# A change to a kernel

A Trainium2 kernel in raw Bass for eight cores. Each change is traced through the code before it is run; then its result is given, and at the end why.

## The inputs

From the reference program:

~~~python
kernel_name = 'mk_hybrid_d1_jaxref_r4_1393a5'
~~~

The reference program's inputs, by name, type and shape, before any split over the cores:

~~~text
L0_attn_a_hidden_states: float32 [16, 1024, 256]
L0_attn_a_Wq: float32 [256, 256]
L0_attn_a_bq: float32 [256]
L0_attn_a_Wk: float32 [256, 256]
L0_attn_a_bk: float32 [256]
L0_attn_a_Wv: float32 [256, 256]
L0_attn_a_bv: float32 [256]
L0_attn_a_Wo: float32 [256, 256]
L0_attn_a_bo: float32 [256]
L0_attn_a_gru_const: float32 [1, 16, 1, 1]
L0_attn_a_gru_W: float32 [8, 16]
L0_attn_a_gru_b: float32 [8]
L0_attn_a_rel_embed: float32 [80, 16]
L0_attn_b_Wqa: float32 [256, 64]
L0_attn_b_Wqb: float32 [64, 256]
L0_attn_b_Wkva: float32 [256, 32]
L0_attn_b_Wkvb: float32 [32, 128]
L0_attn_b_Wout: float32 [256, 256]
L0_attn_b_bout: float32 [256]
L0_ffn_rhs: float32 [256, 256]
~~~

## The kernel

This version passes the check below. Parts that the changes do not touch are left out, as marked.

~~~python
from contextlib import ExitStack
import numpy as np
import concourse.bass as bass
from concourse import mybir
ALU = mybir.AluOpType
ACT = mybir.ActivationFunctionType
F32 = mybir.dt.float32
BF16 = mybir.dt.bfloat16
AX_X = mybir.AxisListType.X
CORES = 8
P = 128
N = 1024
E = 256
H = 16
D = 16
NT = N // P
KE = E // P
G = 4
HG = H // G
VW = 32
VS = D + 1
BANK = 512
BUCKETS = 80
EXACT = 20
SATURATED = 179
BEFORE = SATURATED - 1
NEAR = 2 * BEFORE + P
REACH = BEFORE + P + 2
OFFSET = REACH - BEFORE
RELW = 2 * REACH + 1
STRIP = 16
# ... lines 32 to 37 left out
EVEN_ROWS = 4 * D
COPY_ROW = K_FAR
K_ODD = COPY_ROW + D
SETS = 3
# ... lines 42 to 49 left out
    half = BUCKETS // 2
# ... lines 51 to 57 left out
        lo = P * j if causal else 0
# ... lines 59 to 62 left out
def max_units():
    units = []
    for i in range(NT):
        end = P * (i + 1)
        for half in range((end + BANK - 1) // BANK):
            lo, hi = half * BANK, min(end, (half + 1) * BANK)
# ... lines 69 to 75 left out
        lo = end
    return segments
def build_kernel(nc, a, out):
    B = a["x"].shape[0]
# ... lines 80 to 96 left out
    with ExitStack() as life:
        def keep(name, shape, dt):
            return life.enter_context(nc.sbuf_tensor(name, shape, dt))
# ... lines 100 to 105 left out
        with ExitStack() as first:
            gall = first.enter_context(nc.sbuf_tensor("gall", [P, B, NT, H], F32))
            tabs = first.enter_context(nc.sbuf_tensor("tabs", [P, H, NEAR], F32))
            tabsb = first.enter_context(nc.sbuf_tensor("tabsb", [P, H, NEAR + 2], BF16))
            tables_in = [[life.enter_context(nc.semaphore(f"{name}_in{hg}")) for hg in range(HG)]
                         for name in ("bf16_tables", "tables")]
            v1 = first.enter_context(nc.sbuf_tensor("values", [P, B, NT, H, VS], F32))
            first_group = (first.enter_context(nc.sbuf_tensor("first_queries", [K_ODD, G, N], BF16)),
                           first.enter_context(nc.sbuf_tensor("first_keys", [K_FAR, G, N], BF16)),
                           life.enter_context(nc.semaphore("first_group_in")),
                           first.enter_context(nc.sbuf_tensor("first_differences", [P, G, N // 2], BF16)))
# ... lines 117 to 121 left out
        early_group = (keep("early_queries", [SH_ROW + 3, G, N], BF16), keep("early_keys", [SH_ROW + 3, 1, N], BF16),
                       life.enter_context(nc.semaphore("early_group_in")))
# ... lines 124 to 155 left out
def front_a(nc, a, ident, identb, eps, qw, rs, tabs, tabsb, skew, far_rows, rs_row, gall, q1, k1, kd1, g1, gate1, vt, B, shared,
# ... lines 157 to 180 left out
    with nc.cleanup_on_exit(), ExitStack() as ctx:
        def sb(name, shape, dt):
            return ctx.enter_context(nc.sbuf_tensor(name, shape, dt))
        def sem(name):
            return nc.alloc_semaphore("fa_" + name)
# ... lines 186 to 232 left out
        vg = [m[:, :, :].rearrange("p k n -> p (k n)").rearrange("p (t c) -> p t c", c=BANK) for m in (tp, qp)]
        VG = NT // 2
        gtp = tp[:, 1, 0:BANK].bitcast(BF16)
        gate_tp = tp[0:H, :, BANK:]
# ... lines 237 to 286 left out
        with nc.Block() as block:
            @block.sync
            def _(sp):
# ... lines 290 to 293 left out
                def store_strips():
                    sp.wait_ge(s_rows, ROW_COPIES)
                    strip = skew[1].rearrange("h (r w) -> h r w", w=RELW)
                    sp.dma_start(strip, row_f32[:].unsqueeze(1).to_broadcast([H, STRIP, RELW])).then_inc(s_strip, 16)
                    sp.wait_ge(s_pairs, 2)
                    strip = skew[0].rearrange("h (r w) -> h r w", w=RELW)
                    for parity, row in enumerate(row_pairs):
                        sp.dma_start(strip[:, parity::2, :],
                                     row[:].unsqueeze(1).to_broadcast([H, STRIP // 2, RELW])).then_inc(s_strip, 16)
                def load_first_group():
                    queries, keys, landed, differences = first_group
# ... lines 305 to 309 left out
                    for slot in range(6):
                        rows = slice(slot * D, (slot + 1) * D)
# ... lines 312 to 315 left out
                    for row, part in ((EVEN_ROWS, 0), (EVEN_ROWS + D, 0), (COPY_ROW, 1)):
                        sp.dma_start(differences[row:row + D], drows[part]).then_inc(landed, 16)
                    for rows, dst in ((0, queries), (1, keys)):
                        sp.dma_start(dst[SH_ROW:SH_ROW + 3],
                                     shared.rows01[:, rows:rows + 1].to_broadcast([3, G, N])).then_inc(landed, 16)
# ... lines 321 to 372 left out
            def _(pool):
# ... lines 374 to 393 left out
                def gate_steps(b):
# ... lines 395 to 397 left out
                    pool.tensor_tensor(z[:, 0], gsig[:, :, 1, :], gc[:].unsqueeze(1).to_broadcast([P, NT, H]),
# ... lines 399 to 414 left out
                    pool.tensor_copy(gs[:, :, 1::3, :],
                                     gs[:, :, 0:1, :].to_broadcast([P, NT, 2, H])).then_inc(s_gp, 1)
# ... lines 417 to 430 left out
            def _(v):
# ... lines 432 to 474 left out
                def table_differences():
                    v.wait_ge(s_rows, ROW_COPIES)
                    for parity, row in enumerate(row_pairs):
                        last = row_plain[:, parity:RELW - 1 + parity].rearrange("h (c k) -> h c k", k=2)
                        place = row[:, parity:RELW - 1 + parity].rearrange("h (c k) -> h c k", k=2)
                        v.tensor_tensor(place[:, :, 1], last[:, :, 1], last[:, :, 0], ALU.subtract).then_inc(s_pairs, 1)
# ... lines 481 to 507 left out
                def copy_v(b, half):
# ... lines 509 to 511 left out
                    v.tensor_tensor(vt[:, b, half * VG:(half + 1) * VG, :, 0:D],
                                    vg[half][:, :, 0:E].rearrange("p t (h d) -> p t h d", h=H),
                                    bv[:].rearrange("p (h d) -> p h d", h=H).unsqueeze(1).to_broadcast([P, VG, H, D]),
# ... lines 515 to 551 left out
            def _(act):
                def deviation(n):
# ... lines 554 to 556 left out
                    act.activation(sd[:], mv[:, :, 1], ACT.Sqrt, bias=eps[:, 0:1]).then_inc(s_sd, 1)
# ... lines 558 to 560 left out
                def gate_exp(b):
                    act.wait_ge(s_wp, WP_ALL)
                    for half in (1, 0):
                        act.wait_ge(s_v, 2 * b + 2 - half)
                        for g in range(2):
                            i = act.activation(gexp[:, half * VG:(half + 1) * VG, g, :],
                                               vg[half][:, :, E + g * H:E + (g + 1) * H], ACT.Exp,
                                               bias=gb_neg[:, g:g + 1], scale=-1.0)
                        i.then_inc(s_ge, 1)
                def high_part(b, j):
# ... lines 571 to 576 left out
                    act.activation(full[:, j % 2, :], qp[:, j % 2, :], ACT.Identity, bias=bqk[:, w, j % KE:j % KE + 1],
# ... lines 578 to 588 left out
                last = a["rel_embed"][BUCKETS // 2 - 1:BUCKETS // 2, :]
                for dst, src in ((rel[:], a["rel_embed"]), (rel_last[:], last.broadcast_to([BUCKETS, H])),
# ... lines 591 to 613 left out
            def _(pe):
                def table_rows():
                    pe.wait_ge(s_tv, TAB_REL)
                    for way in range(2):
                        for lo, hi in cut([], 0, RELW):
                            i = pe.matmul(rows_ps[:, way, lo:hi], rel[:], onehot[:, way, lo:hi], start=True, stop=True)
# ... lines 620 to 629 left out
                def project_v_gates(b):
# ... lines 631 to 636 left out
                    for half in (1, 0):
                        for t in range(VG):
                            at = (half * VG + t) * P
                            for k in range(KE):
                                i = pe.matmul(vg[half][:, t, 0:E + 2 * H], hT[:, k, at:at + P], wvg[:, k, :],
                                              start=(k == 0), stop=(k == KE - 1))
                        i.then_inc(s_v, 1)
                def project_qk(b, j):
# ... lines 645 to 647 left out
                    for c in range(2):
                        for k in range(KE):
                            i = pe.matmul(qp[:, j % 2, c * BANK:(c + 1) * BANK], wqk[:, w, k, m * P:(m + 1) * P],
                                          hT[:, k, c * BANK:(c + 1) * BANK], start=(k == 0), stop=(k == KE - 1))
# ... lines 652 to 659 left out
                def turn_gates(b):
                    pe.wait_ge(s_gp, GATE * (b + 1))
                    pe.wait_ge(s_vt, 2 * (b + 1))
                    for t in range(NT):
                        pe.transpose(gate_tp[:, t * P // BANK, t * P % BANK:t * P % BANK + P], z[:, 3, t, :], ident[:])
# ... lines 665 to 679 left out
def attend(nc, tag, B, life, ident, identb, q, k, values, o, inverse, shared, early, pending, far=None, selectors=None):
    causal = far is None
# ... lines 682 to 684 left out
    with ExitStack() as ctx:
        def sb(name, shape, dt):
            return ctx.enter_context(nc.sbuf_tensor(tag + name, shape, dt))
        def sem(name):
            return ctx.enter_context(nc.semaphore(tag + name))
        prob = sb("prob", [P, 2, G, N], F32)
        QA = [early[0] if n == 0 else sb(f"QA{n}", [K0 if causal else K_ODD, G, N], BF16) for n in range(SETS)]
        KA = [early[1] if n == 0 else sb(f"KA{n}", [KT, KG, N], BF16) for n in range(SETS)]
        if not causal:
            DA = [early[3] if n == 0 else sb(f"DA{n}", [P, G, N // 2], BF16) for n in range(SETS)]
            above = sb("above", [P, 2, N // 2], F32)
        OS, rows01, maskb = shared.out, shared.rows01, shared.maskb
# ... lines 697 to 704 left out
        if not causal:
            kd, g1, gate, far_rows, gall, tabs, tabsb, (bf16_tables_in, f32_tables_in) = far
            table_landed = 16 * P // STRIP
            gates = sb("gates", [P, G, N], F32)
            near = sb("near", [P, 2, NEAR], F32)
            DGB = shared.item[:].rearrange("p k n -> p (k n)").bitcast(BF16).rearrange("p (t g c) -> p t g c", t=NT, g=G)
# ... lines 711 to 717 stand in the diff
        s_select = None if causal else sem("selectors_bf16")
        s_masked = sem("later_keys_cleared") if causal else None
        s_zero = None if causal else sem("difference_rows_cleared")
        s_diff = None if causal else sem("odd_less_even_ready")
        s_above = None if causal else sem("odd_above_even")
        s_ld = [sem(f"group_in{n}") for n in range(SETS)]
# ... lines 724 to 726 left out
        PV_0 = 2
        s_pv = sem("key_block_summed")
        s_max_mm = sem("max_scores_ready")
        MAX_0 = 2
        s_max = sem("max_done")
        s_m = sem("max_parts")
        M_STEPS = 6 if causal else 5
        s_mt = sem("max_transposed")
# ... lines 735 to 741 stand in the diff
        s_den = life.enter_context(nc.semaphore(tag + "sums_in"))
        s_item = life.enter_context(nc.semaphore(tag + "first_item_in"))
        s_inv = life.enter_context(nc.semaphore(tag + "inverse_steps"))
        I_0 = 3 * 16
        s_i = life.enter_context(nc.semaphore(tag + "inverses_stored"))
        PROD_0 = 1
# ... lines 748 to 752 left out
        FIRST_BANKS = 8
        loads = 13 if causal else 18
        early_loads = loads + (1 if causal else 2)
        last = B * HG
        todo_s = score_units(causal)
        todo_m = max_units() if causal else [(i, (g,), 0, N) for i in range(NT) for g in range(G)]
        SU, MU = len(todo_s), len(todo_m)
        assert MU % 2 == 0 and SU % 2 == 0
        through = [sum(u[0] <= j for u in todo_s) for j in range(NT)]
        max_through = [sum(u[0] <= i for u in todo_m) for i in range(NT)]
        steps = []
        for u, (j, heads, _) in enumerate(todo_s):
            of_block = through[j] - (through[j - 1] if j > 0 else 0)
            share = u - (through[j] - of_block)
            unmasked = P * j if causal else 0
            at = [unmasked + (N - unmasked) // P * part // of_block * P for part in (share, share + 1)]
            ranges = [tuple(at)] if at[0] < at[1] else []
            if causal and share == of_block - 1:
                ranges.append((unmasked - P, unmasked))
            steps.append((u, None, []) if causal and j == 0 else (u, j - 1, ranges))
        quarters = [(lo, lo + N // 4) for lo in range(0, N, N // 4)]
        if causal:
            steps.append((None, NT - 1, [(P * (NT - 1), N)]))
        width = [(len(todo_s[u][1]) * (N - todo_s[u][2]) if u is not None else 0) + 4 * sum(hi - lo for lo, hi in ranges)
                 for u, _, ranges in steps]
        max_width = [len(u[1]) * (u[3] - u[2]) + 64 for u in todo_m]
# ... lines 779 to 786 stand in the diff
                plan[behind[m * len(behind) // EARLY]].append((2, m))
            else:
                share = (max_done[m] - max_done[EARLY]) / (1 - max_done[EARLY]) * done[TURN_AT]
                plan[next(i for i in range(len(steps)) if done[i] > share)].append((1, m))
        def planned(i, b, hg):
            units = []
            for ahead, m in plan[i]:
                if not (isinstance(b, int) and b * HG + hg + ahead >= last):
                    nb, nh = following(b, hg) if ahead == 1 else following(*following(b, hg))
                    units.append((b * HG + hg + ahead, nb, nh, m))
            return units
        def visit(eng, turn):
            if B > 1:
                for b in range(B - 1):
                    for hg in range(HG):
                        turn(b, hg, False)
            for hg in range(HG):
                turn(B - 1, hg, hg == HG - 1)
# ... lines 805 to 811 left out
        def near_columns(j):
            lo, hi = max(0, P * j - BEFORE), min(N, P * (j + 1) + BEFORE)
            return lo, hi, slice(lo - P * j + BEFORE, hi - P * j + BEFORE)
        def pair_banks(n, u):
            at = u % 4 if n == 0 else 0
            both = mp if at == 0 else (op[:] if at == 3 else sc[:, at - 1]).rearrange("p (k c) -> p k c", k=2)
            return both[:, 0], both[:, 1]
        def max_bank(n, u):
            if n > 0:
                return mp[:, u % 2]
            at = u % FIRST_BANKS
            half = slice(at % 2 * BANK, (at % 2 + 1) * BANK)
            return mp[:, at] if at < 2 else sc[:, at // 2 - 1, half] if at < 6 else op[:, half]
        def invert(vec, n, step):
            if step == 0:
                vec.wait_ge(s_den, DEN_0 + 16 * n)
                vec.wait_ge(s_i, I_0 + 3 * 16 * n)
                vec.reciprocal(iden[:, 0], den[:]).then_inc(s_inv, 1)
            elif step == 1:
                vec.wait_ge(s_inv, 5 * n + 1)
                vec.tensor_copy(iparts[:, 0], iden[:, 0]).then_inc(s_inv, 1)
            elif step == 2:
                vec.wait_ge(s_inv, 5 * n + 2)
                vec.tensor_tensor(iden[:, 1], iden[:, 0], iparts[:, 0], ALU.subtract).then_inc(s_inv, 1)
            elif step == 3:
                vec.wait_ge(s_inv, 5 * n + 3)
                vec.tensor_copy(iparts[:, 1], iden[:, 1]).then_inc(s_inv, 1)
            elif step == 4:
                vec.wait_ge(s_inv, 5 * n + 4)
                vec.tensor_tensor(iparts[:, 2], iden[:, 1], iparts[:, 1], ALU.subtract).then_inc(s_inv, 1)
        inverse_of_group = inverse.rearrange("b q r n -> (b q) r n")
        def store_inverse(sp, n):
            sp.wait_ge(s_inv, 5 * (n + 1))
            for part in range(3):
# ... lines 846 to 852 stand in the diff
                sp.dma_start(o[b, row:row + D, :], OS[g * VW:g * VW + D, :]).then_inc(s_o, 16)
        def store_last(sp):
            store_group(sp, B - 1, HG - 1)
            store_inverse(sp, last)
        def last_inverses(vec):
            for step in range(5):
                invert(vec, last, step)
        def wait_stored(sp):
            sp.wait_ge(s_o, O_0 + G * 16 * last)
            sp.wait_ge(s_i, I_0 + 3 * 16 * (last + 1))
        def before(b, hg):
            return (b, hg - 1) if hg > 0 else (b - 1, HG - 1)
        def following(b, hg):
            return (b, hg + 1) if hg + 1 < HG else (b + 1, 0)
        with nc.Block() as block:
            @block.sync
            def _(sp):
                def load(b, hg):
                    at = (b * HG + hg) % SETS
# ... lines 872 to 876 left out
                    for slot in range(6):
                        rows = slice(slot * D, (slot + 1) * D)
                        sp.dma_start(QA[at][rows], qrows[QSLOT[slot]]).then_inc(s_ld[at], 16)
                        sp.dma_start(KA[at][rows], krows[KSLOT[slot]]).then_inc(s_ld[at], 16)
                    if causal:
                        sp.dma_start(QA[at][SH_ROW:SH_ROW + 3],
                                     rows01[:, 0:1].to_broadcast([3, G, N])).then_inc(s_ld[at], 16)
                    else:
                        sp.dma_start(QA[at][GT_ROW:GT_ROW + 6], g1[b, :, hg * G:(hg + 1) * G, :]).then_inc(s_ld[at], 16)
                        sp.dma_start(KA[at][GT_ROW:GT_ROW + 6], far_rows[:, hg * G:(hg + 1) * G, :]).then_inc(s_ld[at], 16)
                        sp.dma_start(QA[at][COPY_ROW:COPY_ROW + D], qrows[0]).then_inc(s_ld[at], 16)
                        drows = kd[b, :, hg * G * D:(hg + 1) * G * D, :].rearrange("s (h d) n -> s d h n", h=G)
                        sp.wait_ge(s_zero, SETS - 1)
                        for row, part in ((EVEN_ROWS, 0), (EVEN_ROWS + D, 0), (COPY_ROW, 1)):
                            sp.dma_start(DA[at][row:row + D], drows[part]).then_inc(s_ld[at], 16)
                def shift(n):
                    sp.wait_ge(s_mT, n + 1)
                    at = n % SETS
                    for s in range(3):
                        sp.dma_start(QA[at][SH_ROW + s:SH_ROW + s + 1].rearrange("o g (i c) -> o (g i) c", c=P),
                                     mT[s * G * NT:(s + 1) * G * NT, :]).then_inc(s_sh[at], 16)
                def load_gates(b, hg, half):
                    cols = slice(half * BANK, (half + 1) * BANK)
                    src = gate[b, hg * G:(hg + 1) * G, cols].rearrange("(o g) n -> o g n", o=1)
                    sp.dma_start(gates[:, :, cols], src.broadcast_to([P, G, BANK])).then_inc(s_gates[half], 16)
                for s, start in ((s_exp, EXP_0), (s_pv, PV_0), (s_max, MAX_0), (s_os, OS_0), (s_o, O_0),
                                 (s_den, DEN_0), (s_i, I_0)):
# ... lines 904 to 914 left out
                for n in range(1, SETS):
                    sp.dma_start(KA[n][SH_ROW:SH_ROW + 3],
                                 rows01[:, 1:2].to_broadcast([3, KG, N])).then_inc(s_set, 16)
                    if not causal:
                        sp.dma_start(QA[n][SH_ROW:SH_ROW + 3],
                                     rows01[:, 0:1].to_broadcast([3, G, N])).then_inc(s_set, 16)
                if not causal:
                    load_gates(0, 0, 0)
                    sp.dma_start(OS[0:3 * H, 0:KE * P], selectors[0].rearrange("r k p -> r (k p)")).then_inc(s_select_in, 16)
                    sp.dma_start(OS[:, KE * P:(KE + 1) * P], selectors[1]).then_inc(s_select_in, 16)
                shift(0)
                def turn(b, hg, final):
                    n = b * HG + hg
# ... lines 928 to 932 left out
                    if not (isinstance(b, int) and b == B - 1 and hg >= HG - 2):
# ... lines 934 to 939 left out
                        if n > 0:
                            sp.wait_ge(s_pv, PV_0 + NT * n)
# ... lines 942 to 944 left out
                    if not causal and b == 0 and not final and hg + 1 < HG:
                        pending.load_table(sp, 1, hg + 1)
                    store_inverse(sp, n)
                    if not causal and not final:
                        sp.wait_ge(s_prod, PROD_0 + SU * n + through[max(j for j in range(NT) if near_columns(j)[0] < BANK)])
                        load_gates(*following(b, hg), 0)
                    if not final:
                        shift(n + 1)
                    if n == last - 2:
                        sp.wait_ge(s_o, O_0 + G * 16 * HG)
                        sp.wait_ge(s_i, I_0 + 3 * 16 * (HG + 1))
                        sp.dma_start(shared.inv_sums, inverse[1].rearrange("q r n -> (q r) n")).then_inc(s_item, 16)
                        sp.dma_start(shared.item[:], o[0].rearrange("(k p) n -> p k n", p=P)).then_inc(s_item, 16)
                    if causal and not final:
# ... lines 959 to 961 left out
            def _(pool):
                def clear_later_keys(b, hg, final):
                    n = b * HG + hg
                    for j in range(NT):
                        pool.wait_ge(s_exp, EXP_0 + SU * n + through[j])
# ... lines 967 to 969 left out
                def diagonals(b, hg, t):
                    gate = gall[:, b, t, hg * G:(hg + 1) * G].unsqueeze(2).to_broadcast([P, G, P])
                    pool.tensor_tensor(DGB[:, t], ident[:].unsqueeze(1).to_broadcast([P, G, P]), gate,
                                       ALU.mult).then_inc(s_dgb, 1)
                def turn(b, hg, final):
                    n = b * HG + hg
                    after_next = None
                    if not (isinstance(b, int) and b == B - 1 and hg >= HG - 2):
                        after_next = following(*following(b, hg))
                    if b == 0:
                        pool.wait_ge(f32_tables_in[hg], table_landed)
                    for u, (j, (g,), _) in enumerate(todo_s):
                        lo, hi, place = near_columns(j)
                        if u == 0:
                            pool.wait_ge(s_gates[0], 16 * (n + 1))
                        if g == 0 and hi > BANK and near_columns(j - 1)[1] <= BANK:
                            pool.wait_ge(s_gates[1], 16 * (n + 1))
                        pool.wait_ge(s_near, NEAR_0 + SU * n + u - 1)
                        pool.tensor_tensor(near[:, u % 2, 0:hi - lo], gates[:, g, lo:hi], tabs[:, hg * G + g, place],
                                           ALU.mult).then_inc(s_prod, 1)
                        if g == G - 1 and j > 0 and after_next:
                            pool.wait_ge(s_max, MAX_0 + MU * (n + 1) + max_through[j - 1])
                            diagonals(*after_next, j - 1)
                    if after_next:
                        pool.wait_ge(s_max, MAX_0 + MU * (n + 1) + max_through[NT - 1])
# ... lines 995 to 1001 left out
                        pool.wait_ge(s_max, MAX_0 + max_through[t])
                        diagonals(*following(0, 0), t)
                    visit(pool, turn)
            @block.scalar
            def _(act):
                def copy_out(n):
# ... lines 1008 to 1031 stand in the diff
                            j, heads, lo = todo_s[u]
                            if causal:
                                act.wait_ge(s_scores, SU * n + u + 1)
                            else:
                                act.wait_ge(s_near, NEAR_0 + SU * n + u + 1)
                            act.wait_ge(s_pv, PV_0 + NT * n + j - 1)
                            act.activation(prob[:, j % 2, heads[0]:heads[-1] + 1, lo:], score_view(u, heads, lo),
# ... lines 1039 to 1047 stand in the diff
                        odd_after(1, u)
                    pending.wait_parts_stored(act, B - 1)
                visit(act, turn)
            @block.vector
            def _(vec):
                def max_unit(n, u):
                    i, heads, lo, hi = todo_m[u]
                    vec.wait_ge(s_max_mm, MU * n + u + 1)
                    if not causal:
                        vec.wait_ge(s_above, MU * n + u + 1)
                        vec.tensor_tensor_reduce(out=above[:, u % 2], in0=pair_banks(n, u)[0], in1=above[:, u % 2],
# ... lines 1059 to 1061 left out
                    vec.reduce_max(mx[:, lo // BANK, heads[0]:heads[-1] + 1, i],
                                   max_bank(n, u)[:, 0:len(heads) * (hi - lo)].rearrange("p (g c) -> p g c", g=len(heads)),
                                   AX_X).then_inc(s_max, 1)
                def shift_parts(n):
                    flat = mx[:, 0].rearrange("p g i -> p (g i)")
                    vec.wait_ge(s_max, MAX_0 + MU * (n + 1))
# ... lines 1068 to 1071 left out
                    if not isinstance(n, int) or n > 0:
                        vec.wait_ge(s_mT, n)
                    vec.tensor_tensor(mneg[:], zeros[:], flat, ALU.subtract).then_inc(s_m, 1)
                    vec.wait_ge(s_m, M_STEPS * (n + 1) - 4)
                    vec.tensor_tensor(mparts[:, 0], mneg[:], zeros[:], ALU.add).then_inc(s_m, 1)
                    vec.wait_ge(s_m, M_STEPS * (n + 1) - 3)
                    vec.tensor_tensor(mrest[:], mneg[:], mparts[:, 0], ALU.subtract).then_inc(s_m, 1)
                    vec.wait_ge(s_m, M_STEPS * (n + 1) - 2)
                    vec.tensor_tensor(mparts[:, 1], mrest[:], zeros[:], ALU.add).then_inc(s_m, 1)
                    vec.wait_ge(s_m, M_STEPS * (n + 1) - 1)
                    vec.tensor_tensor(mparts[:, 2], mrest[:], mparts[:, 1], ALU.subtract).then_inc(s_m, 1)
# ... lines 1083 to 1088 stand in the diff
                vec.memset(den[:], 1.0).then_inc(s_ones, 1)
                vec.memset(zeros[:], 0.0).then_inc(s_ones, 1)
                vec.wait_ge(s_ones, 2)
                for u in range(MU):
                    max_unit(0, u)
                shift_parts(0)
                copy_turned(0)
                if not causal:
                    vec.wait_ge(s_select_in, 32)
                    vec.tensor_copy(shared.iselb[:].rearrange("r k p -> r (k p)"), OS[0:3 * H, 0:KE * P]).then_inc(s_select, 1)
                    vec.tensor_copy(maskb[:], OS[:, KE * P:(KE + 1) * P]).then_inc(s_select, 1)
                for u in range(EARLY):
                    max_unit(1, u)
                def add_near(n, u):
                    lo, hi, _ = near_columns(todo_s[u][0])
                    vec.wait_ge(s_scores, SU * n + u + 1)
                    vec.wait_ge(s_prod, PROD_0 + SU * n + u + 1)
                    vec.tensor_tensor(sc[:, u % 2, lo:hi], sc[:, u % 2, lo:hi], near[:, u % 2, 0:hi - lo],
                                      ALU.add).then_inc(s_near, 1)
                def turn(b, hg, final):
                    n = b * HG + hg
                    for i, (u, *_) in enumerate(steps):
                        maxima = planned(i, b, hg)
                        if len(maxima) > 1:
                            m = maxima.pop(0)
                            max_unit(m[0], m[3])
                        if not causal and u is not None:
                            add_near(n, u)
# ... lines 1117 to 1127 stand in the diff
                def pieces(pairs):
                    seen, cuts = set(), []
                    for lo, hi, how in pairs:
                        for c0, c1 in cut([], lo, hi):
                            cuts.append((c0, c1, how, c0 // BANK not in seen))
                            seen.add(c0 // BANK)
                    return cuts
                def scores(n, hg, u):
                    at = n % SETS
                    j, heads, first = todo_s[u]
                    keys = slice(j * P, (j + 1) * P)
                    pe.wait_ge(s_exp, EXP_0 + SU * n + u - 1)
                    if causal:
                        for g in heads:
                            base, opens = 0, True
                            if len(heads) > 1:
                                per_bank = len(heads) // 2
                                base = g % len(heads) // per_bank * BANK + g % per_bank * (N - first) - first
                                opens = g % per_bank == 0
                            for c0, c1 in cut([], base + first, base + N):
                                i = pe.matmul(sc[:, u % 2, c0:c1], KA[at][0:K0, 0, keys],
                                              QA[at][0:K0, g, c0 - base:c1 - base], start=opens, stop=True,
                                              skip_group_check=True)
                    else:
                        g = heads[0]
                        split = near_columns(j)[0]
                        todo = [(0, split, K_FAR), (split, N, K_NEAR)]
                        for c0, c1, rows, opens in pieces(todo):
                            i = pe.matmul(sc[:, u % 2, c0:c1], KA[at][0:rows, g, keys], QA[at][0:rows, g, c0:c1],
                                          start=opens, stop=True, skip_group_check=True)
                    i.then_inc(s_scores, 1)
                def bias(bank, i, g, hg, odd):
# ... lines 1160 to 1173 stand in the diff
                    if n == 0:
# ... lines 1175 to 1206 stand in the diff
                        return
                    at = n % SETS
                    i, heads, lo, hi = todo_m[u]
                    bank = max_bank(n, u)
                    pe.wait_ge(s_max, MAX_0 + MU * n + max(u - (FIRST_BANKS if n == 0 else 2) + 1, 1 - MAX_0))
                    if u in (0, 1) and n == 1:
                        pe.wait_ge(s_mT, 1)
                    elif u == 1 and (not isinstance(n, int) or n > 0):
                        pe.wait_ge(s_mT, n)
                    for g in heads:
                        base = (g - heads[0]) * (hi - lo) - lo
                        x = pe.matmul(bank[:, base + lo:base + hi], QA[at][0:K0, g, i * P:(i + 1) * P],
                                      KA[at][0:K0, 0, lo:hi], start=(g == heads[0]), stop=True, skip_group_check=True)
                        if hi == (i + 1) * P:
                            x = pe.matmul(bank[:, base + hi - P:base + hi], identb[:], maskb[:], start=False,
                                          stop=True, skip_group_check=True)
                    x.then_inc(s_max_mm, 1)
                def turn_maxima(n):
# ... lines 1225 to 1230 stand in the diff
                pe.wait_ge(s_set, 16 * (SETS - 1) * (1 if causal else 2))
                pe.wait_ge(s_ld[1], 16 * loads)
                for u in range(EARLY):
                    max_scores(1, 1, u)
                def sums(n, b, hg, j, lo, hi):
                    own = causal and lo == P * j
                    if own:
                        pe.wait_ge(s_masked, NT * n + j + 1)
# ... lines 1239 to 1246 stand in the diff
                            x = pe.matmul(op[VW * g:VW * g + VS, c0:c1], values[:, b, j, head, :],
                                          prob[:, j % 2, g, c0:c1], start=(j == 0 and c0 in begins),
# ... lines 1249 to 1254 stand in the diff
                    for i, (u, j, ranges) in enumerate(steps):
                        maxima = planned(i, b, hg)
                        if maxima and maxima[0][3] == 0:
                            coming = maxima[0][0]
                            early_one = 1 if coming % SETS == 0 else 0
                            pe.wait_ge(s_ld[coming % SETS], 16 * loads * (coming // SETS + 1 - early_one))
# ... lines 1261 to 1266 left out
                            m = maxima.pop(0)
                            max_scores(m[0], m[2], m[3])
                        for lo, hi in ranges:
                            if j >= 0:
                                sums(n, b, hg, j, lo, hi)
                            elif n > 0:
# ... lines 1273 to 1279 stand in the diff
                            sums(n, b, hg, NT - 1, lo, hi)
                visit(pe, turn)
    return Rest(last_inverses, store_last, wait_stored, s_item)
def middle_and_tail(nc, tag, a, ident, identb, eps, qw, rs, xin, o, inverse, wo_dram, bo_dram, xout, following, B, shared, rest_of,
                    life=None):
    with ExitStack() as ctx:
        def sb(name, shape, dt):
            return ctx.enter_context(nc.sbuf_tensor(tag + name, shape, dt))
        def sem(name):
            return ctx.enter_context(nc.semaphore(tag + name))
# ... lines 1290 to 1392 left out
        with nc.Block() as block:
            @block.sync
            def _(sp):
# ... lines 1396 to 1401 left out
                def store(b):
                    for half in range(2):
                        sp.wait_ge(s_x2, 2 * b + half + 1)
                        tokens = slice(half * NT // 2, (half + 1) * NT // 2)
                        sp.dma_start(xout[b, half * BANK:(half + 1) * BANK].rearrange("(t p) c -> p t c", p=P),
                                     xo[:, tokens]).then_inc(s_store, 16)
                def load_group():
# ... lines 1409 to 1413 left out
                    for slot in range(6):
                        rows = slice(slot * D, (slot + 1) * D)
                        sp.dma_start(queries[rows], qrows[QSLOT[slot]]).then_inc(group_in, 16)
                        sp.dma_start(keys[rows], krows[KSLOT[slot]]).then_inc(group_in, 16)
                    sp.dma_start(queries[SH_ROW:SH_ROW + 3],
                                 shared.rows01[:, 0:1].to_broadcast([3, G, N])).then_inc(group_in, 16)
# ... lines 1420 to 1435 left out
            def _(pool):
# ... lines 1437 to 1442 left out
                def add_bias(n):
                    pool.wait_ge(x_in, 16 * (n + 1))
                    pool.tensor_tensor(x[:], x[:], bo[:].unsqueeze(1).to_broadcast([P, NT, E]), ALU.add).then_inc(s_xb, 1)
# ... lines 1446 to 1459 left out
            def _(v):
# ... lines 1461 to 1488 left out
                def first_residual(n):
                    v.wait_ge(s_xb, n + 1)
                    for half in range(2):
                        tokens = slice(half * NT // 2, (half + 1) * NT // 2)
# ... lines 1493 to 1516 left out
                def second_residual(b):
# ... lines 1518 to 1524 left out
                    for half in range(2):
                        wait_past(v, s_fs, 2 * b + half + 1)
                        tokens = slice(half * NT // 2, (half + 1) * NT // 2)
# ... lines 1528 to 1581 left out
            def _(act):
                def deviation(w, turn, s_one, s_two):
                    act.wait_ge(s_one, turn + 1)
                    act.activation(sd[:, w], mv[:, w, :, 1], ACT.Sqrt, bias=eps[:, 0:1]).then_inc(s_two, 1)
                def rounded(n):
                    wait_past(act, s_tb, 2 * n)
                    for half in range(2):
                        tokens = slice(half * NT // 2, (half + 1) * NT // 2)
                        act.wait_ge(s_clamp, 2 * n + half + 1)
                        act.activation(yb[:, tokens], y[:, tokens], ACT.Identity, bias=unround[:, 0:1]).then_inc(s_yb, 1)
                def copy_operand(b):
                    for half in range(2):
                        cols = slice(half * BANK, (half + 1) * BANK)
                        wait_past(act, s_tb, 2 * b + half + 1)
                        act.activation(yT[:, :, cols], turned_operand(b)[:, half], ACT.Copy).then_inc(s_yT, 1)
# ... lines 1597 to 1654 left out
            def _(pe):
                def turn_operand(b):
                    if b > 0:
                        wait_past(pe, s_x1, 2 * (b + 1))
                    for half in range(2):
                        wait_past(pe, s_yb, 2 * b + half + 1)
                        for k in range(KE):
                            for t in halves[half]:
                                at = t * P - half * BANK
                                i = pe.transpose(turned_operand(b)[:, half, k, at:at + P], yb[:, t, k * P:(k + 1) * P], identb[:])
                        i.then_inc(s_tb, 1)
                def ffn(b, half):
                    pe.wait_ge(s_yT, 2 * b + half + 1)
                    for t in halves[half]:
                        for k in range(KE):
                            i = pe.matmul(ffn_out(b)[:, (t + NT // 2) % NT, :], yT[:, k, t * P:(t + 1) * P], qw[:, k, :],
                                          start=(k == 0), stop=(k == KE - 1), skip_group_check=True)
                    i.then_inc(s_f, 1)
                def spread(n):
# ... lines 1674 to 1679 left out
                    for k in range(KE):
                        for c in range(2):
                            i = pe.matmul(ps[:, 2 + k, c * BANK:(c + 1) * BANK], iselb[:, k, :],
                                          inv_sums[:, c * BANK:(c + 1) * BANK], start=True, stop=True)
                        i.then_inc(s_spread, 1)
                def project(n, half):
                    pe.wait_ge(s_on, KE * (n + 1))
                    for t in range(half * NT // 2, (half + 1) * NT // 2):
                        for k in range(KE):
                            i = pe.matmul(yp[:, t, :], oT[:, k, t * P:(t + 1) * P], wo[:, k, :],
                                          start=(k == 0), stop=(k == KE - 1), skip_group_check=True)
# ... lines 1691 to 1698 left out
                def latents(b):
                    pe.wait_ge(w_in, 16 * n_weights)
                    pe.wait_ge(s_hT, KE * (b + 1))
                    for c in range(2):
                        for k in range(KE):
                            i = pe.matmul(ps[0:QL + KVL, PAIR[b], c * BANK:(c + 1) * BANK], wlat[:, k, :],
                                          hT[:, k, c * BANK:(c + 1) * BANK], start=(k == 0), stop=(k == KE - 1))
                    i.then_inc(s_lat_mm, 1)
                def factors(b, j):
# ... lines 1708 to 1714 left out
                    for m in range(2):
                        for c in range(2):
                            cols = slice(c * BANK, (c + 1) * BANK)
                            if j < 2:
                                i = pe.matmul(ps[:, pa + m, cols], wqb[:, m, j * P:(j + 1) * P], lat[0:QL, cols],
                                              start=True, stop=True)
                            else:
                                i = pe.matmul(ps[0:KVH * D, pa + m, cols], wkv[QL:QL + KVL, m, :],
                                              lat[QL:QL + KVL, cols], start=True, stop=True)
                    i.then_inc(s_rot_mm, 1)
                def project_v(b):
                    pe.wait_ge(s_lat, b + 1)
                    for t in range(NT):
                        i = pe.matmul(v_out(b)[:, t, :], lat[QL:QL + KVL, t * P:(t + 1) * P], wkv[QL:QL + KVL, 2, :],
                                      start=True, stop=True, skip_group_check=True)
# ... lines 1730 to 1759 left out
def constants():
# ... lines 1761 to 1768 left out
    isel = np.zeros((HG, 3, G, HG, G, D), np.float32)
# ... lines 1770 to 1819 left out
~~~

## The check

Each version is built for the chip and then run in the instruction-level simulator with its race detector on. The run must end, and the outputs must be finite and agree with the reference within bounds. A version can fail by a data race, a semaphore race, a deadlock, NaN or inf, wrong values, a read of memory that it has not written, or a refusal by the build. The simulator fills memory that was never written with NaN and refuses most reads of bytes that still belong to an earlier tile. The race detector takes semaphore waits and drains, with what follows from them, as order. Queue order serves between TensorE's matmuls and transposes, except in the row-tile case below; on another engine it does not order a compute instruction's write after an earlier compute instruction's read, whatever the distance. It also counts as data races, when nothing orders them, two engines on one PSUM bank and 32-partition quadrant, reads included; two matmuls from different row tiles of one tiling mode into one bank and quadrant; and two Pool instructions in which different Q7 cores both read or both write the same 16 partitions, the cores being counted from each operand's start partition. A wait on an engine's compute instruction covers its earlier compute instructions. Most reads of SBUF or PSUM bytes last written under another tensor's name are refused, padding included.

## Change 1, to the kernel above

~~~diff
--- before.py
+++ after.py
@@ -711,7 +711,7 @@
         sc = ctx.enter_context(nc.psum_tensor(tag + "sc", [P, 2, N], F32))
         mp = ctx.enter_context(nc.psum_tensor(tag + "mp", [P, 2, BANK], F32))
         op = ctx.enter_context(nc.psum_tensor(tag + "op", [P, N], F32))
-        mtp = mp[:, 1, :].bitcast(BF16)
+        mtp = mp[:, 1 if causal else 0, :].bitcast(BF16)
         s_set = sem("prepared")
         s_ones = sem("ones")
         s_select_in = None if causal else sem("selectors_in")
@@ -735,7 +735,9 @@
         s_mT = sem("max_copied")
         s_sh = [sem(f"shift_in{n}") for n in range(SETS)]
         OS_0 = 1
+        OUT_STEPS = 1 if causal else 2
         s_os = life.enter_context(nc.semaphore(tag + "out_copied"))
+        s_first_half = None if causal else sem("first_half_summed")
         O_0 = G * 16
         s_o = life.enter_context(nc.semaphore(tag + "out_stored"))
         DEN_0 = 16
@@ -779,8 +781,9 @@
         done = [sum(width[:i + 1]) / sum(width) for i in range(len(steps))]
         max_done = [sum(max_width[:m]) / sum(max_width) for m in range(MU)]
         TURN_AT = max(i for i in range(len(steps)) if done[i] <= 1 - LEAD[causal])
-        behind = range(TURN_AT + 2, len(steps))
-        EARLY = sum(m < 1 - done[TURN_AT + 1] for m in max_done)
+        COPY_AT = TURN_AT + (1 if causal else 2)
+        behind = range(COPY_AT + 1, len(steps))
+        EARLY = sum(m < 1 - done[COPY_AT] for m in max_done)
         plan = [[] for _ in steps]
         for m in range(MU):
             if m < EARLY:
@@ -846,7 +849,7 @@
                 sp.dma_start(inverse_of_group[n + HG - 1, part * G:(part + 1) * G, :].rearrange("g (c m) -> (g c) m", m=ROW),
                              iparts[:, part, :]).then_inc(s_i, 16)
         def store_group(sp, b, hg):
-            sp.wait_ge(s_os, OS_0 + b * HG + hg + 1)
+            sp.wait_ge(s_os, OS_0 + OUT_STEPS * (b * HG + hg + 1))
             sp.dma_start(den[:], OS[D::VW, :].rearrange("g (c n) -> g c n", n=ROW)).then_inc(s_den, 16)
             for g in range(G):
                 row = (hg * G + g) * D
@@ -1008,24 +1011,20 @@
                     act.wait_ge(s_pv, PV_0 + NT * (n + 1))
                     act.wait_ge(s_o, O_0 + G * 16 * n)
                     act.wait_ge(s_den, DEN_0 + 16 * n)
-                    if n == 0 and not causal:
-                        act.wait_ge(s_select, 2)
                     act.activation(OS[:], op[:], ACT.Copy).then_inc(s_os, 1)
                 def odd_above(n, u):
                     act.wait_ge(s_diff, MU * n + u + 1)
                     act.wait_ge(s_max, MAX_0 + MU * n + u - 1)
                     act.activation(above[:, u % 2], pair_banks(n, u)[1], ACT.Relu).then_inc(s_above, 1)
                 def odd_after(n, u):
-                    if u == 0:
-                        odd_above(n, 0)
                     if u + 1 < MU:
                         odd_above(n, u + 1)
+                    elif n + 1 < last:
+                        odd_above(n + 1, 0)
                 def turn(b, hg, final):
                     n = b * HG + hg
                     for i, (u, *_) in enumerate(steps):
                         maxima = [] if causal else planned(i, b, hg)
-                        if not causal and n > 0 and u == through[0]:
-                            copy_out(n - 1)
                         for m in maxima[:2]:
                             odd_after(m[0], m[3])
                         if u is not None:
@@ -1039,9 +1038,10 @@
                                            ACT.Exp).then_inc(s_exp, 1)
                         for m in maxima[2:]:
                             odd_after(m[0], m[3])
-                    if causal or final:
+                    if causal:
                         copy_out(n)
                 if not causal:
+                    odd_above(0, 0)
                     for u in range(MU):
                         odd_after(0, u)
                     for u in range(EARLY):
@@ -1083,6 +1083,17 @@
                 def copy_turned(n):
                     vec.wait_ge(s_mt, n + 1)
                     vec.tensor_copy(mT[:], mtp[0:3 * G * NT, 0:P]).then_inc(s_mT, 1)
+                def copy_half(n, half):
+                    if half == 0:
+                        vec.wait_ge(s_first_half, n + 1)
+                    else:
+                        vec.wait_ge(s_pv, PV_0 + NT * (n + 1))
+                    vec.wait_ge(s_o, O_0 + G * 16 * n)
+                    vec.wait_ge(s_den, DEN_0 + 16 * n)
+                    if n == 0:
+                        vec.wait_ge(s_select, 2)
+                    cols = slice(half * BANK, (half + 1) * BANK)
+                    vec.tensor_copy(OS[:, cols], op[:, cols]).then_inc(s_os, 1)
                 if not causal:
                     for n in range(1, SETS):
                         vec.memset(DA[n][SH_ROW:], 0.0).then_inc(s_zero, 1)
@@ -1117,11 +1128,16 @@
                         for m in maxima:
                             max_unit(m[0], m[3])
                         invert(vec, n, i - SU // 2)
-                        if not final and i == TURN_AT:
+                        if not causal and n > 0 and i in (2, 4):
+                            copy_half(n - 1, i // 2 - 1)
+                        if not final and i == COPY_AT - 1:
                             shift_parts(n + 1)
-                        if not final and i == TURN_AT + 1:
+                        if not final and i == COPY_AT:
                             vec.wait_ge(s_sh[n % SETS], 48 * (n // SETS + 1))
                             copy_turned(n + 1)
+                    if final and not causal:
+                        copy_half(n, 0)
+                        copy_half(n, 1)
                 visit(vec, turn)
             @block.tensor
             def _(pe):
@@ -1160,14 +1176,13 @@
                     c0, c1 = max(0, P * i - BEFORE), min(N, P * (i + 1) + BEFORE)
                     at = c0 - P * i + BEFORE
                     head = hg * G + g
-                    x = pe.matmul(bank[:, c0 // 2:c1 // 2], DGB[:, i, g, :], tabsb[:, head, at + odd:at + c1 - c0:2],
+                    pe.matmul(bank[:, c0 // 2:c1 // 2], DGB[:, i, g, :], tabsb[:, head, at + odd:at + c1 - c0:2],
+                              start=True, stop=True, skip_group_check=True)
+                    if c1 < N and not odd:
+                        pe.matmul(bank[:, c1 // 2:], DGB[:, i, g, :],
+                                  tabsb[:, head, NEAR:NEAR + 1].to_broadcast([P, (N - c1) // 2]),
                                   start=False, stop=True, skip_group_check=True)
-                    if c1 < N and not odd:
-                        x = pe.matmul(bank[:, c1 // 2:], DGB[:, i, g, :],
-                                      tabsb[:, head, NEAR:NEAR + 1].to_broadcast([P, (N - c1) // 2]),
-                                      start=False, stop=True, skip_group_check=True)
-                    return x
-                def differences(n, u):
+                def difference_bias(n, hg, u):
                     i, (g,), *_ = todo_m[u]
                     if u % G == 0:
                         pe.wait_ge(s_dgb, NT * n + i + 1)
@@ -1175,32 +1190,40 @@
                         wait_past(pe, s_above, u - 3)
                     else:
                         pe.wait_ge(s_above, MU * n + u)
+                    bias(pair_banks(n, u)[1], i, g, hg, 1)
+                def differences(n, u):
+                    i, (g,), *_ = todo_m[u]
                     at = n % SETS
                     pe.matmul(pair_banks(n, u)[1], QA[at][EVEN_ROWS:K_ODD, g, i * P:(i + 1) * P],
-                              DA[at][EVEN_ROWS:K_ODD, g, :], start=True, stop=True, skip_group_check=True)
+                              DA[at][EVEN_ROWS:K_ODD, g, :], start=False, stop=True,
+                              skip_group_check=True).then_inc(s_diff, 1)
                 def pair_scores(n, hg, u):
                     i, (g,), *_ = todo_m[u]
-                    if u == 0:
-                        if n < HG:
-                            pe.wait_ge(bf16_tables_in[hg], table_landed)
-                        if n > 0:
-                            pe.wait_ge(s_mT, n)
-                        differences(n, 0)
-                        bias(pair_banks(n, 0)[1], i, g, hg, 1).then_inc(s_diff, 1)
+                    if u == 0 and n > 0:
+                        pe.wait_ge(s_mT, n)
                     if n == 0:
                         wait_past(pe, s_max, MAX_0 + u - 3)
                     else:
                         pe.wait_ge(s_max, MAX_0 + MU * n + u)
                     at = n % SETS
                     even = pair_banks(n, u)[0]
+                    bias(even, i, g, hg, 0)
+                    if u + 1 < MU:
+                        difference_bias(n, hg, u + 1)
                     pe.matmul(even, QA[at][0:EVEN_ROWS, g, i * P:(i + 1) * P], KA[at][0:EVEN_ROWS, g, 0::2],
-                              start=True, stop=True, skip_group_check=True)
+                              start=False, stop=True, skip_group_check=True).then_inc(s_max_mm, 1)
                     if u + 1 < MU:
                         differences(n, u + 1)
-                    bias(even, i, g, hg, 0).then_inc(s_max_mm, 1)
-                    if u + 1 < MU:
-                        i, (g,), *_ = todo_m[u + 1]
-                        bias(pair_banks(n, u + 1)[1], i, g, hg, 1).then_inc(s_diff, 1)
+                    elif n + 1 < last:
+                        first_differences(n + 1, (hg + 1) % HG)
+                def first_differences(n, hg):
+                    if n < HG:
+                        pe.wait_ge(bf16_tables_in[hg], table_landed)
+                    if n > 0:
+                        early_one = 1 if n % SETS == 0 else 0
+                        pe.wait_ge(s_ld[n % SETS], 16 * loads * (n // SETS + 1 - early_one))
+                    difference_bias(n, hg, 0)
+                    differences(n, 0)
                 def max_scores(n, hg, u):
                     if not causal:
                         pair_scores(n, hg, u)
@@ -1225,6 +1248,8 @@
                     pe.wait_ge(s_m, M_STEPS * (n + 1))
                     pe.transpose(mtp[0:3 * G * NT, 0:P], mparts[:].rearrange("p s m -> p (s m)"), identb[:]).then_inc(s_mt, 1)
                 pe.wait_ge(early[2], 16 * early_loads)
+                if not causal:
+                    first_differences(0, 0)
                 for u in range(MU):
                     max_scores(0, 0, u)
                 turn_maxima(0)
@@ -1239,8 +1264,10 @@
                     else:
                         pe.wait_ge(s_exp, EXP_0 + SU * n + through[j])
                     begins = [P, BANK] if causal else [0, BANK]
-                    if j == 0 and lo == begins[0]:
+                    if j == 0 and causal and lo == begins[0]:
                         pe.wait_ge(s_os, OS_0 + n)
+                    elif j == 0 and not causal and lo in begins:
+                        pe.wait_ge(s_os, OS_0 + 2 * n - 1 + begins.index(lo))
                     for g in range(G):
                         head = hg if causal else hg * G + g
                         for c0, c1 in cut([], lo, hi):
@@ -1249,6 +1276,8 @@
                                           stop=(j == NT - 1), tile_position=(0, VW * g), skip_group_check=True)
                     if own if causal else hi == N:
                         x.then_inc(s_pv, 1)
+                    elif not causal and j == NT - 1 and hi == BANK:
+                        x.then_inc(s_first_half, 1)
                 def turn(b, hg, final):
                     n = b * HG + hg
                     pe.wait_ge(s_sh[n % SETS], 48 * (n // SETS + 1))
@@ -1273,7 +1302,7 @@
                                 sums(n - 1, *before(b, hg), NT - 1, lo, hi)
                         for m in maxima:
                             max_scores(m[0], m[2], m[3])
-                        if not final and i == TURN_AT + 1:
+                        if not final and i == COPY_AT:
                             turn_maxima(n + 1)
                     if final and not causal:
                         for lo, hi in quarters:
~~~

### Trace

1. The hunks in order.
 - `mtp` moves from `mp[:, 1]` to `mp[:, 0]` when not causal.
 - `OUT_STEPS` (2 when not causal) and the semaphore `s_first_half` are added.
 - `COPY_AT` replaces `TURN_AT + 1`. It is `TURN_AT + 2` when not causal, and it shifts `behind` and `EARLY`.
 - `store_group` waits for `OS_0 + OUT_STEPS * (n + 1)`.
 - Scalar: the `s_select` wait leaves `copy_out`. `odd_above` for unit 0 of the next group moves to the end of the present group. `copy_out` is no longer called when not causal.
 - Vector: `copy_half` copies `op` to `OS` in two column halves, at steps 2 and 4, and after the final group.
 - Tensor: the bias matmuls open the banks with `start=True`. The score and difference matmuls follow with `start=False`. `first_differences` is added.
 - Tensor: the `s_os` waits are per half, and `s_first_half` is incremented in `sums`.

2. Shapes. N=1024, G=4, NT=8, so SU=32 and MU=32 when not causal. `pair_banks(n, u)` for n>0 gives `mp[:,0]` for even scores and `mp[:,1]` for differences. For n=0, `at = u % 4` selects mp, sc0, sc1 or op. PSUM holds sc 4 banks, mp 2 and op 2, which is 8 banks.

3. Does the bias with `start=True` clear what is needed? It writes `c0//2:c1//2` with `first_mm`, and all 128 partitions are written. The bits of the whole 2 KiB bank are cleared. The optional far matmul with `start=False` overwrites `c1//2:`, since those bits are clear. The full matmul with `start=False` over 512 columns then adds where bits are set and overwrites where they are clear. Columns below `c0//2` are overwritten. The sum is the same as before. For odd differences with c1<N the tail is simply overwritten by the difference matmul. The algebra closes.

4. Does the interleaving break groups? In `pair_scores` the order is even bias (mp0), `difference_bias(u+1)` (mp1 for n>0), even scores (mp0), differences (mp1). The banks differ. For n=0, unit u+1 uses the next pair. Each bank keeps its own bits.

5. Waits for reuse of the odd bank. `difference_bias(n, hg, u)` with n>0 waits for `s_above >= MU*n + u`, so unit u-1's `odd_above` has read mp1. For u=0, n=2 this needs 64 increments, which covers `odd_above(1, 31)`. For n=1, u=0 it waits for 32, all of group 0. Group 0 also used sc and op as odd banks, and their readers are done at 32. For n=0 `wait_past(s_above, u-3)` covers reuse four units back.

6. Could the early unit 0 collide with `mtp`? `mtp` was in mp1. Now differences(n+1, 0) sit in mp1 from the end of group n's maxima, before `turn_maxima(n)`. With `mtp` in `mp[:,0]`, the transpose clears bank mp0 only, so mp1 survives. The transpose is issued after `pair_scores(n, 31)`, whose even bank mp0 is read by `max_unit(n, 31)`. `turn_maxima` waits for `s_m = 5(n+1)`, which follows `s_max` for all units. The next even bias in mp0 waits for `s_mT >= n` at u=0, so group n-1's copy has read it. That closes for n>0.

7. Group 0: `first_differences(1, 1)` runs after unit 31 of group 0, inside `max_scores(0, 0, 31)`. It waits for `bf16_tables_in[1]` and `s_ld[1] >= 16*loads`, with `n // SETS = 0` and `early_one = 0`, so 288. Who issues `bf16_tables_in[1]` and load 1? Formerly these waits fell after `turn_maxima(0)`. On sync, `shift(0)` waits for `s_mT >= 1`, which needs PE's `turn_maxima(0)`. Load 1 must precede `shift(0)` there. The old code waited for `s_ld[1]` at the EARLY block, after `turn_maxima(0)` but possibly before the SP turn. The lines at 904-914 are left out. The selectors DMA and set loop come before `shift(0)`, and `load` waits for `s_zero`, given by vector memsets issued before group 0's maxima. Loads before `shift(0)` are therefore plausible, but the printed lines do not show it.

8. DGB for group 1. `difference_bias(1, 1, 0)` waits for `s_dgb >= 8*1 + 0 + 1 = 9`. Pool issues diagonals for `following(0, 0)` at block t after `s_max >= MAX_0 + max_through[t]`, with `max_through[0] = 4`. PE has issued unit 31 of group 0 already, so these maxima complete. `DGB[:, 0]` is overwritten after group 0's units of block 0 have been consumed by vector. The even matmul increments `s_max_mm` after its bias. The odd bias for those units also precedes. No cycle arises.

9. Pool's later diagonals. `diagonals(n+2, j-1)` waits for `s_max >= MAX_0 + MU*(n+1) + max_through[j-1]`, that is group n+1's units of block j-1. The last of block 7 for group n+1 ends at unit 31. PE then reaches `first_differences(n+2)` immediately, needing `s_dgb >= 8(n+2)+1`, the diagonal of block 0. Pool issues it during turn n when g=3 and j=1, at u=7, after `s_near` is at u-1=6.
 When does PE reach unit 31 of group n+1? It is in turn n, among steps through `COPY_AT - 1`, late in the turn. Pool's step u=7 needs `s_near` from early steps. No cycle.

10. Group loading for n+2 in turn n. `first_differences(n+2)` needs `s_ld[(n+2)%SETS]`. SP issues load of n+2 in turn n under `not (b == B-1 and hg >= HG-2)`. Some of its conditions are in left-out lines; set (n+2)%3 was used by group n-1, whose scores ended in turn n-1. The old code needed it in turn n too, since EARLY units of n+2 lie after `TURN_AT`. The table of hg: bf16 tables for `n < HG` are left out. For the boundary, `following` of hg is `(hg + 1) % HG`; with n+1 the head group is consistent. The count 16*loads*(n//3 + 1 - early_one): n=2 gives 288, n=3 gives 288, since set 0's first use was the early group. It agrees with the old expression for `coming`.

11. Scalar order. `odd_after(n, 31)` now calls `odd_above(n+1, 0)`, which waits for `s_diff >= MU*(n+1) + 1` and `s_max >= MAX_0 + MU*(n+1) - 1`. With MAX_0=2 this is the count after unit -2 of the group, i.e. `max_unit(n, 30)` complete. `above[:, 0]` was last used by `max_unit(n, 30)`, so the buffer is free. Then `max_unit(n, 31)` needs `s_above >= MU*n + 32`, already issued.
 Does scalar's stall at that point block anything? It blocks later Exp in turn n-1 until PE issues `first_differences(n+1)`, which waits for loads and DGB. Load of n+1 in turn n-1 could wait on `s_pv` or `s_exp` of the turn. Diagonals need `s_near` of early u only, and pool's u=7 needs `s_gates`. The maxima end at `COPY_AT - 1` at the latest, well after u=7. `s_dgb` of block 0 waits on `s_max` of group n's block 0, satisfied.

12. `copy_half`. Turn n, vector step i=2 copies half 0 of n-1, waiting for `s_first_half >= n`. PE issues the previous group's last block in steps with j<0 (j = through-block -1). The steps for u=0..3 have j=-1 with `quarters`: at u=0 range (0,256), u=1 (256,512), u=2 (512,768), u=3 (768,1024), since `of_block = 4`. Half 0 is complete when hi==512, at step 1, and the increment at `hi == BANK` with j=7 fires. Half 1 finishes at step 3, incrementing `s_pv` at hi==N.
 Vector at i=2: `add_near(n, 2)` precedes and needs scores 2, which needs `s_exp` of u=0 or so. PE scores(3) needs `s_exp` of u=2's minus one, not vector's copy. PE step 1's sums need prior Exp of n-1. At i=4, `s_pv >= PV_0 + 8n` comes at PE step 3. Vector's `add_near(4)` needs PE score 4. No cycle.

13. PE reuse of op. At turn n, j=0 sums begin at step 4: lo=0 waits for `s_os >= OS_0 + 2n - 1 = 2n` with OS_0=1. That counts half 0 of group n-1 (2(n-1)+1 = 2n-1, plus base 1 gives 2n). At lo=512 it waits for 2n+1, which covers both halves. n=0 gives waits of 0 and 1, met by the base. At n=0, op also served as a pair bank for u%4==3 and needs its readers done. `op[:]` first half is an even bank, `s_max` of all group 0 precedes `s_mT`, and the second half was read by `above` copies, which maxima follow. This closes.

14. PSUM bank conflict: vector reads op half 0 at i=2 while PE writes half 1, which are separate banks. Half 0 begins anew only after `s_os`. Scalar no longer touches op.

15. OS writes. `copy_half(0)` waits for `s_select >= 2`, its own vector copies reading OS. `s_o >= O_0 + 64n` and `s_den >= DEN_0 + 16n` mean the prior store has been read. Half 1 waits likewise. `store_group` waits for 1+2(n+1), both halves. `s_den` itself: den is rewritten by the store, and `invert(n, step)` in turn n is at `i - SU//2`. The first read at i=16 waits for `s_den` of group n-1. Copies at i=2,4 come earlier. The den WAR ordering on `s_inv` lies in SP's sequence: `store_inverse(n)` follows and waits for 5(n+1), before the next den store.

16. Outside readers of `s_os`: SP's preset to OS_0 stays 1. The last group: the vector's final `copy_half` calls wait for `s_pv` and `s_first_half`, which PE's final `quarters` supply. `rest_of` uses `last_inverses` and `store_last`, not raw `s_os` counts. `s_first_half` is released at context end, when no tail instruction waits on it. TensorE's call of `first_differences` for the next group has the guard n+1 < last. With `last = B*HG - 1` (since `last = B * HG` is a count here), groups 0..B*HG-1 exist.

17. Correction to step 16: `last = B * HG` as printed in the lines, yet `store_inverse(sp, last)` and `wait_stored` with `O_0 + G*16*last` treat it as a count with an offset: `store_inverse` index n stores group n-1's inverse. So `n + 1 < last` means group n+1 exists, and `planned` uses the same bound. Consistent on scalar and PE.

18. `COPY_AT` timing. `shift_parts(n+1)` is at vector step `COPY_AT - 1` after its maxima; units from `m >= EARLY` use `done[i] > share`, share up to below `done[TURN_AT]`, so steps at most `TURN_AT`. `shift_parts` now comes at `TURN_AT + 1`. PE's `turn_maxima(n+1)` at `COPY_AT` precedes `behind` units. `behind` starts at `COPY_AT + 1`, so `max_scores(n+2, 0)` with `s_mT >= n+2` follows the copy. Vector's `copy_turned` at `COPY_AT` waits for `s_mt`. Its wait on `s_sh[n % SETS]` is already satisfied.

19. Forecast. The riskiest new access is unit 0's difference in mp1 held across `turn_maxima`; `mtp = mp[:, 0]` and the wait for `s_above >= MU*n + u` close it. The remaining doubt is the earlier `s_ld[1]` and table waits, whose issue order is in left-out lines. A pass is the likelier result.

Verdict before the run: it passes the check (chance of passing: 75 in 100).

### Result

The version failed with a data race.

~~~text
RaceCondition: Single-core race (core 0)
READ(AQA1) without proper synchronization with prior op WRITE(AQA1) that updates Aprepared to 32, but this READ only waited on Aprepared >= 0 since its last clear or decrement (48 increments before that are not counted). The prior op is SDMA packets on HWDGE queue of SP (qSPDynamicHW) engines 0,1,2 (#98 on engine 0).
Prior Instruction I-765 :  SP DMACopy out=[dt.bfloat16@AQA1_set+393216:[[4096, 3], [1024, 4], [1, 1024]]] in=[dt.bfloat16@rows_set+131072:[[2048, 3], [0, 4], [1, 1024]]] queue=qSPDynamicHW mode=Copy oob_is_err=True cce_op=AluOpType.bypass single_packet=False ant_dge_precooked=False  update:S[Aprepared]+=16
Current Instruction I-5312 :  PE Matmult out=[dt.float32@Amp_set+512:[[1024, 128], [1, 512]]] in=[dt.bfloat16@ADA1_set+131072:[[2048, 57], [1, 512]], dt.bfloat16@AQA1_set+262144:[[4096, 57], [1, 128]]] start_tensor_calc=False stop_tensor_calc=True tile_size=(64, 128) tile_position=(64, 0)  update:S[Aodd_less_even_ready]++1
~~~

## Trying a fix

The message pairs the SP DMA that fills rows of AQA1 from offset 393216, row 96 at 4096 elements a row, with a PE difference matmul that reads 57 rows from offset 262144, row 64. The read covers rows 64 to 120, so it includes SH_ROW. The DMA counts on `s_set`; PE still waits for `s_set` only after `turn_maxima(0)`. Change 1 added `first_differences(n + 1, (hg + 1) % HG)` to unit 31 of group 0, before that wait. Its `s_ld[1]` wait counts other DMAs. Step 7 examined load and tables, not this count. The repair must order the fills before group 1's first difference, with the full 64, because with several DMAs in flight on one semaphore the increments of one can fill the count of another. Placing it in `first_differences` for n == 1 leaves group 0's differences and maxima free. Later groups inherit it, and group 0 waits on `early[2]`.

~~~diff
--- before.py
+++ after.py
@@ -1223,4 +1223,6 @@
                         early_one = 1 if n % SETS == 0 else 0
                         pe.wait_ge(s_ld[n % SETS], 16 * loads * (n // SETS + 1 - early_one))
+                    if n == 1:
+                        pe.wait_ge(s_set, 16 * (SETS - 1) * 2)
                     difference_bias(n, hg, 0)
                     differences(n, 0)
~~~

The wait for 64 covers all four fills before the matmul reads AQA1. The printed SP code issues them before `shift(0)`, the first printed point that needs `turn_maxima(0)`, so a deadlock is unlikely, though lines 904 to 914 are left out. The zeroed rows of DA are ordered through `s_zero`, SP and `s_ld[1]`. A second fault may hide in the earlier table waits or the halved copies; their counts close on the printed lines, so a pass is favoured. Chance of passing: 76 in 100.

The patched version passed the check.

The run confirms that the race is gone and no other fault hid behind it; the patched version was not run on a chip. The patch cures the fault and keeps every hunk of change 1. It gives up the freedom to start group 1's first difference before the four fills land. The later `s_set` wait is now redundant when not causal. Calling `first_differences(1, 1)` after that wait would be another place. No run tested the other hunks alone.

## Why change 1 failed

The deciding rule is on the Trainium skill's DMA page: landed data is known by the full count of that DMA's own semaphore. A count reached by other DMAs into the same buffer that were issued before it says nothing of it.

Before the change, group 1's first difference was issued by `pair_scores` in the `EARLY` loop, which stands after the `s_set` wait in PE's order.

The hazard is real on a chip. `DA[1]` is cleared on rows 96 to 98, so finite stale bytes there contribute 0. A late DMA does harm if the stale bits read as NaN or infinity. That is not run.

The trace in hindsight. Step 7 went wrong. It noted that the old waits stood after `turn_maxima(0)`, but it listed only the tables and `s_ld[1]` and examined them for a deadlock. It mentioned the "set loop" without asking which semaphore announces it.

The printed lines were enough. In the non-causal `load`, `SH_ROW` is not among the DMAs: the six slots fill rows 0 to 95, and the rows above them come from other transfers. The difference matmul spans the constant rows all the same, which is why `DA[n][SH_ROW:]` is cleared. Comparing the set loop with the position of the `s_set` wait shows the missing order.

Step 19 repeated the omission: it named unit 0's difference held in mp1 across `turn_maxima` as the riskiest access and left only `s_ld[1]` and the tables in doubt. The patched version passed with those earlier waits in place, so that doubt about issue order was not the fault.

Step 18's "already satisfied" for the `s_sh` wait holds: PE's `turn` begins with the same wait, and `add_near` has by then waited for that turn's scores. Step 14's "Scalar no longer touches op" is too broad: in group 0, `odd_above` still reads the second half of `op` when `u % 4` is 3. Step 16's `last = B*HG - 1` is false, as step 17 says.

To carry over. When a read of a preloaded buffer moves earlier in an engine's program, list every DMA that fills any of its rows with the semaphore of each. Check that each of those waits, made by the reading engine or by one whose later signal it waits for, still precedes the read, constant rows included.
